# A change to a kernel

A Trainium2 kernel in raw Bass. Each change is traced through the code before it is run; then its result is given, and at the end why.

## The inputs

From the reference program:

~~~python
kernel_name = 'mk_prb_d2_jaxref_r8_f5e472'
~~~

The reference program's inputs, by name, type and shape:

~~~text
L0_attn_x: float32 [4, 1024, 128]
L0_attn_w_ln_z: float32 [128, 128]
L0_attn_b_ln_z: float32 [128]
L0_attn_w_dt: float32 [128, 128]
L0_attn_b_dt: float32 [128]
L0_attn_w_y: float32 [128, 128]
L0_attn_b_y: float32 [128]
L0_attn_w_yact: float32 [128, 128]
L0_attn_b_yact: float32 [128]
L0_attn_h0: float32 [128]
L0_attn_w_fc: float32 [512, 128]
L0_attn_b_fc: float32 [512]
L0_attn_w_fcact: float32 [512, 128]
L0_attn_b_fcact: float32 [512]
L0_attn_w_out: float32 [128, 512]
L0_attn_b_out: float32 [128]
L0_attn_g_sio: float32 [128]
L0_attn_g_ffn: float32 [128]
L0_ffn_kernel: bfloat16 [128, 128]
L0_ffn_input_scale: float32 [1]
L0_ffn_kernel_scale: float32 [1]
L0_ffn_bias: bfloat16 [128]
L1_attn_wq: float32 [128, 128]
L1_attn_w_down: float32 [128, 64]
L1_attn_wk_up: float32 [64, 128]
L1_attn_wv_up: float32 [64, 128]
L1_attn_wo: float32 [128, 128]
L1_ffn_Wg: float32 [8, 128, 512]
L1_ffn_Wu: float32 [8, 128, 512]
L1_ffn_Wd: float32 [8, 512, 128]
~~~

## The kernel

This version passes the check below. Parts that the changes do not touch are left out, as marked.

~~~python
from contextlib import ExitStack
import numpy as np
import concourse.bass as bass
from concourse import mybir
F32 = mybir.dt.float32
F16 = mybir.dt.float16
BF16 = mybir.dt.bfloat16
U32 = mybir.dt.uint32
ALU = mybir.AluOpType
ACT = mybir.ActivationFunctionType
AX = mybir.AxisListType
P = 128
B, T = 4, 1024
NT = T // P
HT = NT // 2
HALF = T // 2
FF0 = 4
NE, FE = 8, 4
SLOTS = NE * FE * 2
LAT = 64
H, D = 16, 8
G = 4
NG = H // G
PAGE = 32
LN_EPS, RMS_EPS = 1e-5, 1e-6
SCALE = float(1.0 / np.sqrt(np.float32(D)))
FIXED_ROW, MASK_ROW, MAX_ROW = 3 * D, 32, 96
S_ROWS, ST_ROWS = 96, 98
BIG = 60000.0
W_Z, W_DT, W_Y, W_YACT, W_FC, W_FCACT, W_OUT, NW0 = 0, 1, 2, 3, 4, 8, 12, 16
(V_BZ, V_BDT, V_BY, V_BYACT, V_H0, V_GSIO, V_GFFN, V_BOUT, V_SIN, V_SK, V_BFC) = range(11)
V_BFCACT, NV_IN = V_BFC + FF0, V_BFC + 2 * FF0
V_NBDT, V_RIN, V_RK, V_SC, NV = (NV_IN + i for i in range(5))
STATS1, RSTD1, XR, XN, XB, AMAX, QUANT0 = 0, 1, 2, 4, 6, 6, 7
B_IN, SCAN, SCALES, H_LO = 9, 10, 10, 12
# ... lines 36 to 38 left out
USES = [(4, "xrT0 xrT1"), (5, "z0 z1"), (8, "dt0 dt1"), (9, "yact0 yact1"), (10, "qT0"), (11, "y80"), (13, "y0 y1"),
# ... lines 40 to 43 left out
PE_USES = {}
# ... lines 45 to 47 left out
S_USES = [[(0, 0, 128, 0), (2, 0, 384, 128)], [(1, 0, 256, 0), (5, 512, 256, 256)],
          [(4, 512, 128, 0), (6, 512, 384, 128)], [(3, 0, 512, 0)], [(4, 0, 512, 0)], [(5, 0, 512, 0)],
          [(6, 0, 512, 0)], [(7, 0, 512, 0)], [(7, 512, 512, 0)]]
NS = G * len(S_USES)
assert sum(S0_SLOTS.values()) == NS
SETS = [[0], [1, 7], [2, 6], [3, 5], [4]]
def columns(j):
    return T - P * j
PACKS = []
# ... lines 57 to 61 left out
        for _h in range(0, G, 2):
            PACKS.append((_p, _h // 2, [(_h, 4, 0), (_h + 1, 4, columns(4))]))
NPACK = len(PACKS)
WHERE = {(h, j): (place, col) for _, place, items in PACKS for h, j, col in items}
PIECES = [[(j, c) for j in js for c in range(2) if P * j < HALF * (c + 1)] for js in SETS]
PV_BEHIND = {4 * p + 5 + i: [(0, p, i)] for p in range(3) for i in range(len(PIECES[p]))}
PV_BEHIND[16], PV_BEHIND[17] = [(0, 3, 0)], [(0, 3, 1), (0, 3, 2)]
PV_BEHIND[0] = [(1, 4, 0)]
assert [len(pieces) for pieces in PIECES] == [2, 3, 3, 3, 1]
MAX0_SLOT = 62
S_TAIL = [2, 2, 2, 2]
S_BEFORE = 4
S_BEHIND0 = [2, 2, 2, 2, 2, 2, 2, 2, 2, 2, 2, 2, 2, 2, 0, 0, 0, 0]
S_BEHIND = [2]*16 + [0, 0]
OUT_BEHIND, MAX_BEHIND, PO_BEHIND, FIN_BEHIND = 4, 16, 1, 2
EARLY = 2
LAG = 4
UNITS = [2, 3, 4, 12, 13, 14, 15, 16] * 2 + [33, 34, 36, 37, 38, 39, 40, 41]
UNITS_BEHIND = {}
for _u, _slot in enumerate(sorted(UNITS)):
    UNITS_BEHIND.setdefault(_slot, []).append(_u)
assert S_BEFORE + sum(S_BEHIND) == NS and sum(S_TAIL) + sum(S_BEHIND0) == NS
FRONT = [use for s in sorted(PE_USES) for use in PE_USES[s]]
S0 = [("s", 0, u) for u in range(NS)]
MAX0 = [("s", 0, NS), ("s", 0, NS + 1)]
S1 = [("s", 1, u) for u in range(sum(S_TAIL))]
FIN = [("fin", 0), ("fin", 1)]
def s_uses(g, k):
    before, behind = (sum(S_TAIL), S_BEHIND0) if g == 0 else (S_BEFORE, S_BEHIND)
    first = before + sum(behind[:k])
    return range(0 if k == 0 and g > 0 else first, first + behind[k])
def attention_order(fin):
    order = []
    for g in range(NG):
# ... lines 96 to 105 left out
BEFORE = FRONT + S0 + MAX0 + S1 + attention_order(False)
CYCLE = FRONT + S0 + MAX0 + S1 + attention_order(True)
LAST = FIN
assert len(BEFORE) % 2 == 0 and len(CYCLE) % 2 == 0
READER = {"xrT": ("xrT_lo", 2), "z": ("sz_ready", 2), "dt": ("a_ready", 2), "yact": ("yact_ready", 2),
# ... lines 111 to 115 left out
def read_by(n, use):
    kind = use[0]
    if kind == "s":
        _, g, u = use
        if u >= NS:
            return "maxrow_ready", 2 * NG * n + 2 * g + u - NS + 1
        return "scores_read", NS * (NG * n + g) + u + 1
    if kind == "o":
        return "att_ready", 2 * NG * n + 2 * use[1] + use[2] + 1
    name, per = READER[kind]
    return name, per * n + use[1] + (2 if kind in ("q", "qs") else 0) + 1
def position(n, use):
    if use[0] == "fin":
        return (LAST if isinstance(n, int) and n == B - 1 else CYCLE), n
    if isinstance(n, int) and n == 0:
        return BEFORE, None
    return CYCLE, n - 1
FEATURE = np.array([D * (G * g + h) + d for g in range(NG) for d in range(D) for h in range(G)])
def rope_tables():
    inv = 1.0 / 10000.0 ** (np.arange(0, D, 2, dtype=np.float32) / D)
    ang = np.outer(np.arange(T, dtype=np.float32), inv)
    d = FEATURE % D
    sign = np.where(d % 2 == 0, np.float32(-1), np.float32(1))[:, None]
    cos, sin = (f(ang).astype(np.float32).T[d // 2] for f in (np.cos, np.sin))
    return np.ascontiguousarray(cos), np.ascontiguousarray(sin * sign)
def fixed_rows():
    page = np.arange(T) // PAGE
    rows = np.arange(T // PAGE)[:, None]
    q, k = (np.zeros((n - FIXED_ROW, T), np.float16) for n in (MAX_ROW, ST_ROWS))
    at = slice(MASK_ROW - FIXED_ROW, MASK_ROW - FIXED_ROW + T // PAGE)
    q[at] = np.where(page[None] == rows, BIG, 0.0)
    k[at] = np.where(page[None] > rows, -BIG, 0.0)
    k[MAX_ROW - FIXED_ROW:] = 1.0
    return q, k
def build(nc, x, vecs, w0_in, w1_in, w1u_in, wf_in, k8, bias8, c_ident, c_cos, c_sin, c_maskq, c_maskk, out):
    with ExitStack() as ctx:
        def sb(name, shape, dt=F32):
            return ctx.enter_context(nc.sbuf_tensor(name, shape, dt))
        def ps(name, shape, dt=F32):
            return ctx.enter_context(nc.psum_tensor(name, shape, dt))
        sem = {}
# ... lines 157 to 169 left out
        ).split():
            sem[name] = ctx.enter_context(nc.semaphore(name))
# ... lines 172 to 179 left out
        WQ, WQS, WDN, WO = slice(0, 128), slice(128, 256), slice(256, 320), slice(320, 448)
        WK, WKS, WV = slice(0, 128), slice(128, 256), slice(256, 384)
# ... lines 182 to 202 left out
        x_nat = sb("x_nat", [P, NT, P])
# ... lines 204 to 210 left out
        y8 = tmp[:, 0, 0:HT * P // 2].bitcast(BF16).rearrange("p (t d) -> p t d", d=P)
# ... lines 212 to 222 left out
        QO = [sb(f"qo{i}", [P, G, T], F16) for i in range(3)]
        KO = [sb(f"ko{i}", [P, G, T], F16) for i in range(3)]
# ... lines 225 to 238 left out
        y_out = x1
# ... lines 240 to 244 left out
        ring = [ps(f"ring{i}", [P, HALF]) for i in range(2)]
        ring16 = [r[:].bitcast(F16) for r in ring]
        HC = [slice(0, HALF), slice(HALF, T)]
        def tiles(c):
            return slice(HT * c, HT * c + HT)
        def index_and_before(n, use):
            order, cycle = position(n, use)
            i = order.index(use)
            before = i // 2
            if cycle is not None:
                before = before + len(BEFORE) // 2 + cycle * (len(CYCLE) // 2)
            return order, i, before
        def tail_uses(i):
            return range(sum(S_TAIL[:i]), sum(S_TAIL[:i + 1]))
        def filled(b, g):
            return (2 if g % 3 == 0 else 1) * b + g // 3 + 1
        def s0_uses(s):
            first = sum(m for t, m in S0_SLOTS.items() if t < s)
            return range(first, first + S0_SLOTS.get(s, 0))
        def bank(n, use):
            return index_and_before(n, use)[1] % 2
        def wait_full(eng, n, use):
            _, i, before = index_and_before(n, use)
            eng.wait_ge(ring_full[i % 2], before + 1)
        def wait_free(eng, n, use):
            order, i, _ = index_and_before(n, use)
            if order is BEFORE and i < 2:
                return
            if i >= 2:
                last = order[i - 2]
                m = n if order is LAST else n + (use[0] == "fin") - (last[0] == "fin")
            else:
                last = CYCLE[len(CYCLE) - 2 + i]
                m = n if use[0] == "fin" else n - 1
            name, value = read_by(m, last)
            eng.wait_ge(sem[name], value)
        block = ctx.enter_context(nc.Block())
        @block.sync
        def _(sp):
            def load_x(n):
                sp.dma_start(x_nat[:], x[bass.ds(n, 1)].rearrange("b (t p) d -> p (b t) d", p=P)
                             ).then_inc(sem["x_loaded"], 16)
# ... lines 287 to 297 left out
            def stage_unit(u):
                if u >= 4:
                    sp.wait_ge(sem["wf_lo"], u - 3)
                sp.dma_start(stage[u % 4], wf_in[:, u, :]).then_inc(w_staged[u % 4], 16)
# ... lines 302 to 308 left out
            def scatter(b, g, parts="kq"):
                i = g % 3
                rows = slice(D * G * g, D * G * (g + 1))
                for part in parts:
                    operand, rotated, order = (KO, kh, (0, 1, 0)) if part == "k" else (QO, qh, (0, 0, 1))
                    for at, which in enumerate(order):
                        sp.dma_start(operand[i][D * at:D * at + D, :, :], rotated[rows, which, :]).then_inc(qk_loaded[i], 16)
            def put_max(b, g):
                sp.wait_ge(sem["maxrow_ready"], 2 * NG * b + 2 * g + 2)
                for s in range(2):
                    sp.dma_start(QO[g % 3][MAX_ROW + s:MAX_ROW + s + 1, :, :], maxrow[:, s, :]).then_inc(max_loaded[g % 3], 16)
            def first_groups(n):
                for part in "kq":
                    for half in ("hi", "lo"):
                        sp.wait_ge(sem[f"{part}_{half}"], 2 * n + 2)
                    scatter(n, 0, part)
                for g in (1, 2):
                    scatter(n, g)
            def attention(b, fin):
                put_max(b, 0)
                if fin:
                    sp.wait_ge(sem["up_full"], SLOTS * b)
                for name in ("xT_hi", "xT_lo"):
                    sp.wait_ge(sem[name], 2 * b + 2)
                sp.dma_start(exT[:], xT[:]).then_inc(sem["handed_over"], 16)
                if fin:
                    store(b - 1)
                put_max(b, 1)
                sp.wait_ge(sem["st_full"], NPACK * (NG * b + 1))
                scatter(b, 3)
                put_max(b, 2)
                put_max(b, 3)
            def store(b):
                for c in range(2):
                    sp.wait_ge(sem["y_ready"], 2 * b + c + 1)
                    sp.dma_start(out[bass.ds(b, 1)].rearrange("b (t p) d -> p (b t) d", p=P)[:, tiles(c), :],
                                 y_out[:, tiles(c), :]).then_inc(sem["stored"], 16)
            first_groups(0)
            attention(0, False)
# ... lines 348 to 355 left out
        STEPS = 7
        @block.gpsimd
        def _(pool):
            nc.gpsimd.memset(ln_eps[:], LN_EPS)
            nc.gpsimd.memset(rms_eps[:], RMS_EPS)
            nc.gpsimd.memset(neg_half[:], -0.5).then_inc(sem["half_made"], 1)
            pool.wait_ge(sem["half_made"], 1)
            def weights(u):
                pool.wait_ge(sem["wf_hi"], u + 1)
                nc.gpsimd.tensor_tensor(wf[:, u, 1, :], stage[u % 4], wf[:, u, 0, :], ALU.subtract).then_inc(sem["wf_lo"], 1)
            def chain(n, first):
                count = [first]
                def link(ins):
                    ins.then_inc(sem["pool_steps"], 1)
                    count[0] += 1
                    pool.wait_ge(sem["pool_steps"], STEPS * n + count[0])
                return link
            MEAN, VAR = mv[:, :, 0], mv[:, :, 1]
            def rstd1(n):
                pool.wait_ge(sem["stats1"], n + 1)
                link = chain(n, 0)
                link(nc.gpsimd.tensor_tensor(st[:, 0, :], VAR, ln_eps[:], ALU.add))
                link(nc.gpsimd.tensor_tensor(st[:, 2, :], st[:, 0, :], rms_eps[:], ALU.mult))
                link(nc.gpsimd.tensor_tensor(st[:, 1, :], st[:, 2, :], VAR, ALU.add))
                nc.gpsimd.tensor_tensor(st[:, 3, :], st[:, 1, :], neg_half[:], ALU.pow).then_inc(sem["ln1_ready"], 1)
            def rstd2(n):
                pool.wait_ge(sem["stats2"], n + 1)
                link = chain(n, 3)
                link(nc.gpsimd.tensor_tensor(st[:, 0, :], MEAN, MEAN, ALU.mult))
                link(nc.gpsimd.tensor_tensor(st[:, 1, :], st[:, 0, :], VAR, ALU.add))
                link(nc.gpsimd.tensor_tensor(st[:, 0, :], st[:, 1, :], rms_eps[:], ALU.add))
                nc.gpsimd.tensor_tensor(st[:, 4, :], st[:, 0, :], neg_half[:], ALU.pow).then_inc(sem["r2_ready"], 1)
            def rstd3(n):
                pool.wait_ge(sem["stats3"], n + 1)
                link = chain(n, 6)
                link(nc.gpsimd.tensor_tensor(st[:, 0, :], VAR, ln_eps[:], ALU.add))
                nc.gpsimd.tensor_tensor(st[:, 5, :], st[:, 0, :], neg_half[:], ALU.pow).then_inc(sem["ln2_ready"], 1)
            def front(n, s):
                if s == RSTD1:
                    rstd1(n)
                if s == RSTD1 + 2:
                    nc.gpsimd.tensor_tensor(st[:, 2, :], st[:, 0, :], neg_half[:], ALU.pow).then_inc(sem["ln1_ready"], 1)
                if s == RSTD2:
                    rstd2(n)
                if s == RSTD3:
                    rstd3(n)
                for name, i in PE_USES.get(s - 1, ()):
                    if name in ("ks", "qs"):
                        hi, lo, dst = ("k_hi", "k_lo", kh) if name == "ks" else ("q_hi", "q_lo", qh)
                        pool.wait_ge(sem[hi], 2 * n + i + 1)
                        nc.gpsimd.tensor_tensor(dst[:, 1, HC[i]], misc[:, i, :], dst[:, 0, HC[i]], ALU.subtract
                                                ).then_inc(sem[lo], 1)
                    if name == "fc":
                        f, c = i // 2, i % 2
                        pool.wait_ge(sem["hid_hi"], 2 * FF0 * n + i + 1)
                        nc.gpsimd.tensor_tensor(hid[:, f, T + HALF * c:T + HALF * c + HALF], hid32[i % 2],
                                                hid[:, f, HALF * c:HALF * c + HALF], ALU.subtract).then_inc(sem["hid_lo"], 1)
            def expert_lo(b, s):
                pool.wait_ge(sem["e_hi"], SLOTS * b + s + 1)
                nc.gpsimd.tensor_tensor(e_lo[s % 5], h32[s % 3], e_hi[s % 5], ALU.subtract).then_inc(sem["e_lo"], 1)
            def experts(b, more):
                for s in range(SLOTS + 1):
                    if s:
                        expert_lo(b, s - 1)
                    if more and s < SLOTS:
                        front(b + 1, s)
# ... lines 422 to 429 left out
        def _(pe):
            def three(o, whi, wlo, xhi, xlo, start, stop, inc=None):
                nc.tensor.matmul(o, whi, xhi, start=start, stop=False)
                nc.tensor.matmul(o, whi, xlo, start=False, stop=False)
                mm = nc.tensor.matmul(o, wlo, xhi, start=False, stop=stop)
                if inc is not None:
                    mm.then_inc(inc, 1)
            def turn(n, use, src, idt, dst=None):
                wait_free(pe, n, use)
                i = bank(n, use)
                r = (dst or ring)[i]
                for t in range(HT):
                    mm = nc.tensor.transpose(r[:, P * t:P * t + P], src(HT * use[-1] + t), idt)
                mm.then_inc(ring_full[i], 1)
            def product(n, use, w, at, xs, c, rows=P, m=P):
                wait_free(pe, n, use)
                i = bank(n, use)
                three(ring[i][0:m, :], w[0:rows, 0, at], w[0:rows, 1, at], xs[0:rows, 0, HC[c]],
                      xs[0:rows, 1, HC[c]], True, True, ring_full[i])
            def w0block(at):
                return w0[:, :, at, :]
# ... lines 451 to 530 left out
            def maxima(b, g):
                pe.wait_ge(sem["max_steps"], 3 * (NG * b + g + 1))
                for s in range(2):
                    use = ("s", g, NS + s)
                    wait_free(pe, b, use)
                    i = bank(b, use)
                    nc.tensor.transpose(ring16[i][0:G * NT, 0:P], mhl[:, s, :], ident16[:]).then_inc(ring_full[i], 1)
            def front(n, s):
                for use in PE_USES.get(s, ()):
                    front_use(n, use)
            def first_scores(n, s, i):
                for u in s0_uses(s)[i:i + 1]:
                    scores(n, 0, u)
            def first_maxima(n, s):
                if s == MAX0_SLOT:
                    maxima(n, 0)
# ... lines 547 to 582 left out
            def output(b, g):
                for c in range(2):
                    pe.wait_ge(sem["po_ready"], 2 * (NG * b + g) + c + 1)
                    turn(b, ("o", g, c), lambda t: po[:, P * t:P * t + P], ident[:])
            def finish(b):
                for c in range(2):
                    pe.wait_ge(sem["fT_ready"], 2 * b + c + 1)
                    turn(b, ("fin", c), lambda t: fT[:, P * t:P * t + P], ident[:])
            def attention(b, fin):
                for g in range(NG):
                    for k in range(NPACK):
                        pieces = [(g - back, p, i) for back, p, i in PV_BEHIND.get(k, ()) if g >= back]
                        uses = list(s_uses(g, k)) if g + 1 < NG else []
                        if k == 0 and g > 0:
                            for u in uses[:S_BEFORE]:
                                scores(b, g + 1, u)
                            uses = uses[S_BEFORE:]
                        for step in range(max(len(uses), 1 + len(pieces))):
                            if step < len(uses):
                                scores(b, g + 1, uses[step])
                            if step == 0:
                                pack(b, g, k)
                            elif step <= len(pieces):
                                times_v(b, *pieces[step - 1])
                        if k == OUT_BEHIND and g > 0:
                            output(b, g - 1)
                        if k == FIN_BEHIND and g == 0 and fin:
                            finish(b - 1)
                        if k == MAX_BEHIND and g + 1 < NG:
                            maxima(b, g + 1)
                times_v(b, NG - 1, len(SETS) - 1, 0)
                gate_up(b, 0)
                output(b, NG - 1)
                gate_up(b, 1)
                pe.wait_ge(sem["att_ready"], 2 * NG * (b + 1))
                for c in range(2):
                    turn(b, ("attT", c), lambda t: att[:, t, :], ident[:])
                for c in range(2):
                    pe.wait_ge(sem["attT_lo"], 2 * b + c + 1)
                    three(acc[c][:], w1[:, 0, WO], w1[:, 1, WO], attT[:, 0, HC[c]], attT[:, 1, HC[c]], True, False)
                    for t in range(HT):
                        nc.tensor.matmul(acc[c][:, P * t:P * t + P], x2[:, HT * c + t, :], ident[:], start=False, stop=False)
            def unit(s):
                return s // (2 * FE), s // 2 % FE, s % 2
# ... lines 627 to 641 left out
            def down(b, s):
                e, f, c = unit(s)
                pe.wait_ge(sem["e_lo"], SLOTS * b + s + 1)
                ws = slice(P * f, P * f + P)
                three(acc[c][:], wf[:, 3 * e + 2, 0, ws], wf[:, 3 * e + 2, 1, ws], e_hi[s % 5], e_lo[s % 5],
                      False, s >= SLOTS - 2, sem["down_done"])
            def experts(b, more):
                for s in range(SLOTS + LAG):
                    if s < SLOTS:
                        if s >= EARLY:
                            gate_up(b, s, b + 1 if more else None)
                        if more:
                            front(b + 1, s)
                            first_scores(b + 1, s, 1)
                    if s >= LAG:
                        down(b, s - LAG)
                    if more and s < SLOTS:
                        first_scores(b + 1, s, 2)
                        first_maxima(b + 1, s)
                    if more and s >= SLOTS:
                        for u in tail_uses(s - SLOTS):
                            scores(b + 1, 1, u)
# ... lines 664 to 681 left out
        def _(act):
            act.wait_ge(sem["w0_loaded"], 2 * 16)
            for i in range(2):
                nc.scalar.activation(w0[:, 0, 8 * i:8 * i + 8, :].rearrange("p a b -> p (a b)"), w0nat[:, T * i:T * i + T],
                                     ACT.Copy).then_inc(sem["w0_hi"], 1)
            act.wait_ge(sem["w1_loaded"], 2 * 16)
            nc.scalar.activation(w1[:, 0, :], w1nat, ACT.Copy).then_inc(sem["w1_hi"], 1)
            nc.scalar.activation(w1u[:, 0, :], w1unat, ACT.Copy).then_inc(sem["w1_hi"], 1)
            act.wait_ge(sem["vec_loaded"], 16)
            act.wait_ge(sem["vec_steps"], 1)
            def vcol(i):
                return vec[:, i:i + 1]
            def hi_of(n, use, dst, name, scale=1.0, rows=P):
                wait_full(act, n, use)
                nc.scalar.activation(dst[0:rows, 0, HC[use[1]]], ring[bank(n, use)][0:rows, :], ACT.Copy,
                                     scale=scale).then_inc(sem[name], 1)
            def front_use(n, use):
# ... lines 699 to 702 left out
                elif name == "z":
                    if isinstance(n, int) and c == 0:
                        act.wait_ge(sem["w0_lo"], 2)
                    wait_full(act, n, use)
                    nc.scalar.activation(sz[:, HC[c]], r[:], ACT.Sigmoid, bias=vcol(V_BZ)).then_inc(sem["sz_ready"], 1)
                elif name == "dt":
                    wait_full(act, n, use)
                    nc.scalar.activation(sdt[:, HC[c]], r[:], ACT.Sigmoid, bias=vcol(V_BDT)).then_inc(sem["sdt_ready"], 1)
                    nc.scalar.activation(a_dec[:, HC[c]], r[:], ACT.Sigmoid, scale=-1.0,
                                         bias=vcol(V_NBDT)).then_inc(sem["a_ready"], 1)
                elif name == "yact":
                    wait_full(act, n, use)
                    nc.scalar.activation(sy[:, HC[c]], r[:], ACT.Silu, bias=vcol(V_BYACT)).then_inc(sem["yact_ready"], 1)
                elif name == "qT":
                    wait_full(act, n, use)
                    nc.scalar.activation(qT[:, HC[c]], ring16[bank(n, use)][:, 0:HALF], ACT.Copy).then_inc(sem["qT_ready"], 1)
                elif name == "xr2T":
                    hi_of(n, use, xrT, "xr2T_hi", vcol(V_GFFN))
                elif name == "fcact":
                    if c >= 2:
                        act.wait_ge(sem["hid_ready"], 2 * FF0 * n + c - 1)
                    wait_full(act, n, use)
                    nc.scalar.activation(gated[:, c % 2, :], r[:], ACT.Silu,
                                         bias=vcol(V_BFCACT + c // 2)).then_inc(sem["fcact_ready"], 1)
                elif name == "out":
                    wait_full(act, n, use)
                    nc.scalar.activation(oT[:, HC[c]], r[:], ACT.Identity, bias=vcol(V_BOUT)).then_inc(sem["oT_ready"], 1)
                elif name == "xT":
# ... lines 731 to 733 left out
                elif name == "v":
                    wait_full(act, n, use)
                    nc.scalar.activation(v1[:, tiles(c), :, 0:D], r[:].rearrange("p (t h d) -> p t h d", t=HT, h=H),
                                         ACT.Copy).then_inc(sem["v_ready"], 1)
            def front_hi(n, use):
                name, c = use
                if name == "fc":
                    act.wait_ge(sem["hid_ready"], 2 * FF0 * n + c + 1)
                    nc.scalar.activation(hid[:, c // 2, HALF * (c % 2):HALF * (c % 2) + HALF], hid32[c % 2],
                                         ACT.Copy).then_inc(sem["hid_hi"], 1)
                elif name in ("ks", "qs"):
                    which, dst = ("k_hi", kh) if name == "ks" else ("q_hi", qh)
                    act.wait_ge(sem["rot_ready"], 4 * n + (0 if name == "ks" else 2) + c + 1)
                    nc.scalar.activation(dst[:, 0, HC[c]], misc[:, c, :], ACT.Copy).then_inc(sem[which], 1)
            def front(n, s):
                for use in PE_USES.get(s, ()):
                    front_use(n, use)
                for use in PE_USES.get(s - 1, ()):
                    front_hi(n, use)
                if s == SCAN + 1:
                    act.wait_ge(sem["h_ready"], n + 1)
                    nc.scalar.activation(h_hl[:, 0, :], hT, ACT.Copy).then_inc(sem["h_hi"], 1)
            def weights(u):
                act.wait_ge(w_staged[u % 4], 16 * (u // 4 + 1))
                nc.scalar.activation(wf[:, u, 0, :], stage[u % 4], ACT.Copy).then_inc(sem["wf_hi"], 1)
            def copy_out(b, g):
                act.wait_ge(sem["pv_done"], len(SETS) * (NG * b + g + 1))
                for c in range(2):
                    nc.scalar.activation(po[:, HC[c]], acc[c][:], ACT.Copy).then_inc(sem["po_ready"], 1)
            def finish(b):
                for c in range(2):
                    act.wait_ge(sem["down_done"], SLOTS * b + SLOTS - 1 + c)
                    nc.scalar.activation(fT[:, HC[c]], acc[c][:], ACT.Copy).then_inc(sem["fT_ready"], 1)
            def attention(b, fin):
                if fin:
                    finish(b - 1)
                for g in range(NG):
                    for k in range(NPACK):
                        p, place, items = PACKS[k]
                        n = sum(columns(j) for _, j, _ in items)
                        buf = (len(SETS) * g + p) % 2
                        if place == 0 and (g > 0 or p >= 2):
                            act.wait_ge(sem["pv_done"], len(SETS) * (NG * b + g) + p - 1)
                        act.wait_ge(sem["st_full"], NPACK * (NG * b + g) + k + 1)
                        nc.scalar.activation(probs[:, buf, place, 0:n], pair[k % 2][:, 0:n], ACT.Exp,
                                             scale=SCALE).then_inc(sem["exp_done"], 1)
                        if k == PO_BEHIND and g > 0:
                            copy_out(b, g - 1)
                copy_out(b, NG - 1)
                expert_silu(b, 0)
                for c in range(2):
                    use = ("attT", c)
                    wait_full(act, b, use)
                    nc.scalar.activation(attT[:, 0, HC[c]], ring[bank(b, use)][:], ACT.Copy).then_inc(sem["attT_hi"], 1)
            def expert_silu(b, s):
                if s >= 2:
                    act.wait_ge(sem["h32_ready"], SLOTS * b + s - 1)
                act.wait_ge(sem["gate_full"], SLOTS * b + s + 1)
                nc.scalar.activation(sg[:, s % 2, :], pair[0][:, HC[s % 2]], ACT.Silu).then_inc(sem["silu_ready"], 1)
            def expert_hi(b, s):
                if s >= 5:
                    act.wait_ge(sem["down_done"], SLOTS * b + s - 4)
                act.wait_ge(sem["h32_ready"], SLOTS * b + s + 1)
                nc.scalar.activation(e_hi[s % 5], h32[s % 3], ACT.Copy).then_inc(sem["e_hi"], 1)
            def experts(b, more):
                for s in range(SLOTS + 1):
                    if 1 <= s < SLOTS:
                        expert_silu(b, s)
                    if s:
                        expert_hi(b, s - 1)
                    if more and s < SLOTS:
                        front(b + 1, s)
            for s in range(SLOTS):
                front(0, s)
                for u in UNITS_BEHIND.get(s, ()):
                    weights(u)
            attention(0, False)
            with act.Fori(0, B - 1) as b:
                experts(b, True)
                attention(b + 1, True)
            experts(B - 1, False)
            finish(B - 1)
        @block.vector
        def _(dve):
            def col(i):
                return vec[:, i:i + 1]
            nc.vector.memset(v1[:, :, :, D:D + 1], 1.0).then_inc(sem["v_ones"], 1)
            for z in acc:
                ins = nc.vector.memset(z[:], 0.0)
            ins.then_inc(sem["outs_made"], 1)
            dve.wait_ge(sem["vec_loaded"], 16)
            dve.wait_ge(sem["ident_loaded"], 16)
            nc.vector.tensor_copy(ident16[:], ident[:])
            nc.vector.tensor_scalar(col(V_NBDT), col(V_BDT), -1.0, None, ALU.mult)
            nc.vector.reciprocal(col(V_RIN), col(V_SIN))
            nc.vector.reciprocal(col(V_RK), col(V_SK))
            nc.vector.tensor_tensor(col(V_SC), col(V_SIN), col(V_SK), ALU.mult).then_inc(sem["vec_steps"], 1)
            dve.wait_ge(sem["vec_steps"], 1)
            def quantise(dst, src, rcp, shape, step, parts=(0, 1)):
                v, m = (tmp[:, i, 0:shape[0] * shape[1]] for i in range(2))
                v3 = v.rearrange("p (a b) -> p a b", b=shape[1])
                m3 = m.rearrange("p (a b) -> p a b", b=shape[1])
                if 0 in parts:
                    step(nc.vector.tensor_scalar(v3, src, rcp, None, ALU.mult))
                    step(nc.vector.tensor_scalar(m.bitcast(U32), v.bitcast(U32), 0x7F800000, None, ALU.bitwise_and))
                    step(nc.vector.tensor_scalar(m, m, 2.0 ** -6, 1.5 * 2.0 ** 20, ALU.max, ALU.mult))
                if 1 in parts:
                    step(nc.vector.tensor_tensor(v, v, m, ALU.add))
                    return nc.vector.tensor_tensor(dst, v3, m3, ALU.subtract)
            def weights_lo():
                for i in range(2):
                    dve.wait_ge(sem["w0_hi"], i + 1)
                    nc.vector.tensor_tensor(w0[:, 1, 8 * i:8 * i + 8, :].rearrange("p a b -> p (a b)"),
                                            w0nat[:, T * i:T * i + T],
                                            w0[:, 0, 8 * i:8 * i + 8, :].rearrange("p a b -> p (a b)"),
                                            ALU.subtract).then_inc(sem["w0_lo"], 1)
                dve.wait_ge(sem["w1_hi"], 2)
                nc.vector.tensor_tensor(w1[:, 1, :], w1nat, w1[:, 0, :], ALU.subtract).then_inc(sem["w1_lo"], 1)
                nc.vector.tensor_tensor(w1u[:, 1, :], w1unat, w1u[:, 0, :], ALU.subtract).then_inc(sem["w1_lo"], 1)
            def quantise_kernel():
                count = [1]
                def link(ins):
                    ins.then_inc(sem["vec_steps"], 1)
                    count[0] += 1
                    dve.wait_ge(sem["vec_steps"], count[0])
# ... lines 859 to 864 left out
                link(quantise(k8q[:].rearrange("p (a b) -> p a b", a=1), k8b[:].rearrange("p (a b) -> p a b", a=1),
                              col(V_RK), (1, P), link))
                nc.vector.tensor_tensor(k8q[:], k8q[:], big, ALU.add).then_inc(sem["kq_ready"], 1)
                dve.wait_ge(sem["kq_ready"], 1)
            def lo_of(n, use, dst, hi, name, scale=1.0, rows=P):
                c = use[1]
                dve.wait_ge(sem[hi], 2 * n + c + 1)
                nc.vector.scalar_tensor_tensor(dst[0:rows, 1, HC[c]], ring[bank(n, use)][0:rows, :], scale,
                                               dst[0:rows, 0, HC[c]], ALU.mult, ALU.subtract).then_inc(sem[name], 1)
            def row_stats(src, half):
                for t in range(HT * half, HT * half + HT):
                    ins = nc.vector.bn_stats(raw6[:, t, :], src[:, t, :])
                return ins
            def aggregate(rows, name, n):
                dve.wait_ge(sem[rows], n + 1)
                dve.sem_inc(sem["rows_counted"], 1)
                for t in range(NT):
                    ins = nc.vector.bn_aggr(mv[:, t, :], raw6[:, t, :])
                ins.then_inc(sem[name], 1)
            QSTEPS = 8
            def centred(dst, src, scale_row, half):
                for t in range(HT * half, HT * half + HT):
                    ins = nc.vector.tensor_scalar(dst[:, t, :], src[:, t, :], mv[:, t, 0:1], st[:, scale_row, t:t + 1],
                                                  ALU.subtract, ALU.mult)
                return ins
            def quantise_half(n, half, part):
                k = [4 * half + 3 * part]
                def step(ins):
                    ins.then_inc(sem["quant_steps"], 1)
                    k[0] += 1
                    dve.wait_ge(sem["quant_steps"], QSTEPS * n + k[0])
                last = quantise(qb[:, tiles(half), :], xb[:, tiles(half), :], col(V_RIN), (HT, P), step, (part,))
                if part:
                    last.then_inc(sem["q_ready"], 1)
            def scale_of_tokens(n):
                dve.wait_ge(sem["amax_ready"], n + 1)
                nc.vector.tensor_scalar(amax[:], amax[:], col(V_RIN), 464.0, ALU.mult, ALU.is_gt).then_inc(sem["sc_ready"], 1)
                dve.wait_ge(sem["sc_ready"], 3 * n + 1)
                nc.vector.tensor_scalar(amax[:], amax[:], 3e38, 3e38, ALU.mult, ALU.mult).then_inc(sem["sc_ready"], 1)
                dve.wait_ge(sem["sc_ready"], 3 * n + 2)
                nc.vector.tensor_scalar(sc_tok[:], amax[:], 0.0, col(V_SC), ALU.mult, ALU.add).then_inc(sem["sc_ready"], 1)
            def front_use(n, use):
                name, c = use
                r = ring[bank(n, use)]
                r3 = r[:].rearrange("p (t d) -> p t d", d=P)
                if name == "xrT":
                    lo_of(n, use, xrT, "xrT_hi", "xrT_lo", col(V_GSIO))
                elif name == "y8":
                    wait_full(dve, n, use)
                    dve.wait_ge(sem["sc_ready"], 3 * n + 3)
                    if c == 1:
                        dve.wait_ge(sem["x_y8_ready"], 2 * n + 1)
                    for t in range(HT):
                        ins = nc.vector.tensor_scalar(y8[:, t, :], r[:, P * t:P * t + P],
                                                      sc_tok[:, HT * c + t:HT * c + t + 1], None, ALU.mult)
                    ins.then_inc(sem["y8_read"], 1)
                    dve.wait_ge(sem["y8_read"], 2 * n + c + 1)
                    nc.vector.tensor_tensor(y8, y8, bias_bc[:].rearrange("p (o d) -> p o d", o=1).to_broadcast([P, HT, P]),
                                            ALU.add).then_inc(sem["y8_ready"], 1)
                    dve.wait_ge(sem["y8_ready"], 2 * n + c + 1)
                    nc.vector.tensor_tensor(x_nat[:, tiles(c), :], x_nat[:, tiles(c), :], y8, ALU.add
                                            ).then_inc(sem["x_y8_ready"], 1)
                elif name == "y":
                    wait_full(dve, n, use)
                    dve.wait_ge(sem["yact_ready"], 2 * n + c + 1)
                    nc.vector.scalar_tensor_tensor(yT[:, HC[c]], r[:], col(V_BY), sy[:, HC[c]],
                                                   ALU.add, ALU.mult).then_inc(sem["yT_ready"], 1)
                elif name == "ynat":
                    wait_full(dve, n, use)
                    nc.vector.tensor_tensor(x1[:, tiles(c), :], r3, xn[:, tiles(c), :], ALU.add).then_inc(sem["x1_ready"], 1)
                elif name == "xr2T":
                    lo_of(n, use, xrT, "xr2T_hi", "xr2T_lo", col(V_GFFN))
                elif name == "fc":
                    if c >= 2:
                        dve.wait_ge(sem["hid_lo"], 2 * FF0 * n + c - 1)
                    dve.wait_ge(sem["fcact_ready"], 2 * FF0 * n + c + 1)
                    wait_full(dve, n, use)
                    nc.vector.scalar_tensor_tensor(hid32[c % 2], r[:], col(V_BFC + c // 2), gated[:, c % 2, :],
                                                   ALU.add, ALU.mult).then_inc(sem["hid_ready"], 1)
                elif name == "onat":
                    wait_full(dve, n, use)
                    nc.vector.tensor_tensor(x2[:, tiles(c), :], r3, x1[:, tiles(c), :], ALU.add).then_inc(sem["onat_read"], 1)
                    dve.wait_ge(sem["onat_read"], 2 * n + c + 1)
                    dve.wait_ge(sem["x_y8_ready"], 2 * n + c + 1)
                    nc.vector.tensor_tensor(x2[:, tiles(c), :], x2[:, tiles(c), :], x_nat[:, tiles(c), :],
                                            ALU.add).then_inc(sem["x2_ready"], 1)
                elif name == "xT":
                    lo_of(n, use, xT, "xT_hi", "xT_lo")
# ... lines 953 to 960 left out
                elif name in ("ks", "qs"):
# ... lines 962 to 967 left out
                    dve.wait_ge(sem["rope2"], j + 1)
                    nc.vector.tensor_tensor(misc[:, c, :], tmp[:, 0, :], tmp[:, 1, :], ALU.add).then_inc(sem["rot_ready"], 1)
            def half_of(s, first):
                return s - first if s in (first, first + 1) else None
            def front(n, s):
                if s == STATS1:
                    dve.wait_ge(sem["x_loaded"], 16 * n + 16)
                    row_stats(x_nat, 0)
                    row_stats(x_nat, 1).then_inc(sem["rows1"], 1)
                if s == RSTD1:
                    aggregate("rows1", "stats1", n)
                if (half := half_of(s, XR)) is not None:
                    dve.wait_ge(sem["ln1_ready"], 2 * n + 1)
                    centred(xr, x_nat, 3, half).then_inc(sem["xr_ready"], 1)
                if s == H_LO:
                    dve.wait_ge(sem["h_hi"], n + 1)
# ... lines 984 to 988 left out
                if s == SCAN:
                    dve.wait_ge(sem["b_ready"], 2 * n + 2)
                    dve.wait_ge(sem["a_ready"], 2 * n + 2)
                    nc.vector.tensor_tensor_scan(hT, a_dec, sz, col(V_H0), ALU.mult, ALU.add).then_inc(sem["h_ready"], 1)
                if (half := half_of(s, XR2)) is not None:
                    dve.wait_ge(sem["r2_ready"], n + 1)
# ... lines 995 to 1002 left out
                if (half := half_of(s, XN)) is not None:
                    dve.wait_ge(sem["ln1_ready"], 2 * n + 2)
                    centred(xn, x_nat, 2, half).then_inc(sem["xn_ready"], 1)
                if s == XB:
                    dve.wait_ge(sem["xn_ready"], 2 * n + 2)
# ... lines 1008 to 1022 left out
                if (part := half_of(s, QUANT1)) is not None:
                    dve.wait_ge(sem["x_y8_ready"], 2 * n + 1)
                    quantise_half(n, 1, part)
                if (half := half_of(s, STATS3)) is not None:
# ... lines 1027 to 1032 left out
            def first_scores(n, s, places):
                for u in s0_uses(s)[places]:
                    scores(n, 0, u)
                    if u == NS - 1:
                        maxima_steps(n, 0)
                if s == MAX0_SLOT and places.stop is None:
                    maxima_rows(n, 0)
# ... lines 1040 to 1055 left out
            def maxima_steps(b, g):
                m = mx[g % 2]
                done = 3 * (NG * b + g)
                dve.wait_ge(sem["scores_read"], NS * (NG * b + g + 1))
                nc.vector.tensor_tensor(m[:, :, 4:8], m[:, :, 4:8], m[:, :, 8:12], ALU.max).then_inc(sem["max_steps"], 1)
                dve.wait_ge(sem["max_steps"], done + 1)
                parts = [mhl[:, s, :].rearrange("p (h i) -> p h i", h=G) for s in range(2)]
                nc.vector.tensor_scalar(parts[0], m[:, :, 0:8], -1.0, None, ALU.mult).then_inc(sem["max_steps"], 1)
                dve.wait_ge(sem["max_steps"], done + 2)
                nc.vector.scalar_tensor_tensor(parts[1], m[:, :, 0:8], -1.0, parts[0], ALU.mult, ALU.subtract
                                               ).then_inc(sem["max_steps"], 1)
            def maxima_rows(b, g):
                for s in range(2):
                    use = ("s", g, NS + s)
                    wait_full(dve, b, use)
                    if s == 0 and not (isinstance(b, int) and b == 0 and g == 0):
                        before = (g - 1) % NG
                        dve.wait_ge(max_loaded[before % 3], 32 * (filled(b, before) if g else 2 * b))
                    nc.vector.tensor_copy(maxrow[:, s, :], ring16[bank(b, use)][0:G * NT, 0:P]).then_inc(sem["maxrow_ready"], 1)
            def output(b, g):
                if g == 0 and not isinstance(b, int):
                    dve.wait_ge(sem["stored"], 32 * b)
                for c in range(2):
                    use = ("o", g, c)
                    no = 2 * (NG * b + g) + c
                    r = ring[bank(b, use)][:].rearrange("p (t h r) -> p t h r", t=HT, h=G)
                    wait_full(dve, b, use)
                    nc.vector.reciprocal(rden[:, c], r[:, :, :, D]).then_inc(sem["rden_ready"], 1)
                    dve.wait_ge(sem["rden_ready"], no + 1)
                    nc.vector.tensor_tensor(att[:, tiles(c), 32 * g:32 * g + 32].rearrange("p t (h d) -> p t h d", h=G),
                                            r[:, :, :, 0:D],
                                            rden[:, c].rearrange("p t (h o) -> p t h o", o=1).to_broadcast([P, HT, G, D]),
                                            ALU.mult).then_inc(sem["att_ready"], 1)
            def finish(b):
                for c in range(2):
                    use = ("fin", c)
                    wait_full(dve, b, use)
                    nc.vector.tensor_copy(y_out[:, tiles(c), :], ring[bank(b, use)][:].rearrange("p (t d) -> p t d", d=P)
                                          ).then_inc(sem["y_ready"], 1)
            def attention(b, fin):
                for g in range(NG):
                    for k in range(NPACK):
                        if g + 1 < NG:
                            for u in s_uses(g, k):
                                scores(b, g + 1, u)
                                if u == NS - 1:
                                    maxima_steps(b, g + 1)
                        if k == OUT_BEHIND and g > 0:
                            output(b, g - 1)
                        if k == FIN_BEHIND and g == 0 and fin:
                            finish(b - 1)
                    if g + 1 < NG:
                        maxima_rows(b, g + 1)
                output(b, NG - 1)
                for c in range(2):
                    dve.wait_ge(sem["attT_hi"], 2 * b + c + 1)
                    nc.vector.tensor_tensor(attT[:, 1, HC[c]], ring[bank(b, ("attT", c))][:], attT[:, 0, HC[c]], ALU.subtract
                                            ).then_inc(sem["attT_lo"], 1)
            def expert_gated(b, s):
                if s >= 3:
                    dve.wait_ge(sem["e_lo"], SLOTS * b + s - 2)
                dve.wait_ge(sem["silu_ready"], SLOTS * b + s + 1)
                dve.wait_ge(sem["up_full"], SLOTS * b + s + 1)
                nc.vector.tensor_tensor(h32[s % 3], pair[1][:, HC[s % 2]], sg[:, s % 2, :], ALU.mult).then_inc(sem["h32_ready"], 1)
            def experts(b, more):
                for s in range(SLOTS):
                    if more:
                        first_scores(b + 1, s, slice(0, 1))
                    expert_gated(b, s)
                    if more:
                        front(b + 1, s)
                        first_scores(b + 1, s, slice(1, None))
                if more:
                    for u in range(sum(S_TAIL)):
                        scores(b + 1, 1, u)
            for s in range(SLOTS):
                front(0, s)
                first_scores(0, s, slice(0, None))
                if s == 1:
                    weights_lo()
                if s == 3:
                    quantise_kernel()
            for u in range(sum(S_TAIL)):
                scores(0, 1, u)
            attention(0, False)
            with dve.Fori(0, B - 1) as b:
                experts(b, True)
                attention(b + 1, True)
            experts(B - 1, False)
            finish(B - 1)
def stacked(blocks):
    return np.ascontiguousarray(np.concatenate(blocks, axis=1))
def kernel(**inputs):
    import concourse.bacc as bacc
    from concourse.bass_utils import run_bass_kernel_spmd
    nc = bacc.Bacc("TRN2", target_bir_lowering=False, num_devices=1)
    a = {name: np.asarray(v) for name, v in inputs.items()}
    cos, sin = rope_tables()
    maskq, maskk = fixed_rows()
    def att0(name):
        return a[f"L0_attn_{name}"]
    def spread(v):
        return np.broadcast_to(v, (P,))
    vectors = [att0(n) for n in ("b_ln_z", "b_dt", "b_y", "b_yact", "h0", "g_sio", "g_ffn", "b_out")]
    vectors += [spread(a["L0_ffn_input_scale"]), spread(a["L0_ffn_kernel_scale"])]
    vectors += list(att0("b_fc").reshape(FF0, P)) + list(att0("b_fcact").reshape(FF0, P))
    w0 = [att0(n).T for n in ("w_ln_z", "w_dt", "w_y", "w_yact")]
    w0 += [att0(n)[P * f:P * f + P].T for n in ("w_fc", "w_fcact") for f in range(FF0)]
    w0 += [att0("w_out")[:, P * f:P * f + P].T for f in range(FF0)]
    partner = FEATURE ^ 1
    wq, wk = a["L1_attn_wq"], a["L1_attn_wk_up"]
    experts = np.stack([a["L1_ffn_Wg"], a["L1_ffn_Wu"],
                        a["L1_ffn_Wd"].reshape(NE, FE, P, P).transpose(0, 2, 1, 3).reshape(NE, P, FE * P)], axis=1)
    arrays = {
        "x": a["L0_attn_x"], "vecs": np.stack(vectors, axis=1), "w0_in": stacked(w0),
        "w1_in": stacked([wq[:, FEATURE], wq[:, partner], a["L1_attn_w_down"], a["L1_attn_wo"]]),
        "w1u_in": stacked([wk[:, FEATURE], wk[:, partner], a["L1_attn_wv_up"]]),
        "wf_in": experts.reshape(3 * NE, P, FE * P).transpose(1, 0, 2),
        "k8": a["L0_ffn_kernel"], "bias8": a["L0_ffn_bias"],
        "c_ident": np.eye(P, dtype=np.float32), "c_cos": cos, "c_sin": sin, "c_maskq": maskq, "c_maskk": maskk}
    arrays = {name: np.ascontiguousarray(v) for name, v in arrays.items()}
    args = [nc.dram_tensor(n, v.shape, mybir.dt.from_np(v.dtype), kind="ExternalInput").ap() for n, v in arrays.items()]
    y = nc.dram_tensor("y", (B, T, P), F32, kind="ExternalOutput").ap()
    build(nc, *args, y)
    r = run_bass_kernel_spmd(nc, [arrays], core_ids=[0])
    return r.results[0]["y"]
~~~

## The check

Each version is built for the chip and then run in the instruction-level simulator with its race detector on. The run must end, and the outputs must be finite and agree with the reference within bounds. A version can fail by a data race, a semaphore race, a deadlock, NaN or inf, wrong values, a read of memory that it has not written, or a refusal by the build. The simulator fills memory that was never written with NaN and refuses most reads of bytes that still belong to an earlier tile.

## Change 1, to the kernel above

~~~diff
--- before.py
+++ after.py
@@ -74,6 +74,7 @@
 S_BEHIND0 = [2, 2, 2, 2, 2, 2, 2, 2, 2, 2, 2, 2, 2, 2, 0, 0, 0, 0]
 S_BEHIND = [2]*16 + [0, 0]
 OUT_BEHIND, MAX_BEHIND, PO_BEHIND, FIN_BEHIND = 4, 16, 1, 2
+RESULT_BEHIND = 3
 EARLY = 2
 LAG = 4
 UNITS = [2, 3, 4, 12, 13, 14, 15, 16] * 2 + [33, 34, 36, 37, 38, 39, 40, 41]
@@ -400,6 +401,10 @@
                 if s == RSTD3:
                     rstd3(n)
                 for name, i in PE_USES.get(s - 1, ()):
+                    if name == "y8":
+                        pool.wait_ge(sem["y8_ready"], 2 * n + i + 1)
+                        nc.gpsimd.tensor_tensor(x_nat[:, tiles(i), :], x_nat[:, tiles(i), :], y8, ALU.add
+                                                ).then_inc(sem["x_y8_ready"], 1)
                     if name in ("ks", "qs"):
                         hi, lo, dst = ("k_hi", "k_lo", kh) if name == "ks" else ("q_hi", "q_lo", qh)
                         pool.wait_ge(sem[hi], 2 * n + i + 1)
@@ -760,6 +765,12 @@
                 act.wait_ge(sem["pv_done"], len(SETS) * (NG * b + g + 1))
                 for c in range(2):
                     nc.scalar.activation(po[:, HC[c]], acc[c][:], ACT.Copy).then_inc(sem["po_ready"], 1)
+            def result(b):
+                for c in range(2):
+                    use = ("fin", c)
+                    wait_full(act, b, use)
+                    nc.scalar.activation(y_out[:, tiles(c), :], ring[bank(b, use)][:].rearrange("p (t d) -> p t d", d=P),
+                                         ACT.Copy).then_inc(sem["y_ready"], 1)
             def finish(b):
                 for c in range(2):
                     act.wait_ge(sem["down_done"], SLOTS * b + SLOTS - 1 + c)
@@ -779,6 +790,8 @@
                                              scale=SCALE).then_inc(sem["exp_done"], 1)
                         if k == PO_BEHIND and g > 0:
                             copy_out(b, g - 1)
+                        if k == RESULT_BEHIND and g == 0 and fin:
+                            result(b - 1)
                 copy_out(b, NG - 1)
                 expert_silu(b, 0)
                 for c in range(2):
@@ -813,6 +826,7 @@
                 attention(b + 1, True)
             experts(B - 1, False)
             finish(B - 1)
+            result(B - 1)
         @block.vector
         def _(dve):
             def col(i):
@@ -921,9 +935,6 @@
                     dve.wait_ge(sem["y8_read"], 2 * n + c + 1)
                     nc.vector.tensor_tensor(y8, y8, bias_bc[:].rearrange("p (o d) -> p o d", o=1).to_broadcast([P, HT, P]),
                                             ALU.add).then_inc(sem["y8_ready"], 1)
-                    dve.wait_ge(sem["y8_ready"], 2 * n + c + 1)
-                    nc.vector.tensor_tensor(x_nat[:, tiles(c), :], x_nat[:, tiles(c), :], y8, ALU.add
-                                            ).then_inc(sem["x_y8_ready"], 1)
                 elif name == "y":
                     wait_full(dve, n, use)
                     dve.wait_ge(sem["yact_ready"], 2 * n + c + 1)
@@ -1086,12 +1097,6 @@
                                             r[:, :, :, 0:D],
                                             rden[:, c].rearrange("p t (h o) -> p t h o", o=1).to_broadcast([P, HT, G, D]),
                                             ALU.mult).then_inc(sem["att_ready"], 1)
-            def finish(b):
-                for c in range(2):
-                    use = ("fin", c)
-                    wait_full(dve, b, use)
-                    nc.vector.tensor_copy(y_out[:, tiles(c), :], ring[bank(b, use)][:].rearrange("p (t d) -> p t d", d=P)
-                                          ).then_inc(sem["y_ready"], 1)
             def attention(b, fin):
                 for g in range(NG):
                     for k in range(NPACK):
@@ -1102,8 +1107,6 @@
                                     maxima_steps(b, g + 1)
                         if k == OUT_BEHIND and g > 0:
                             output(b, g - 1)
-                        if k == FIN_BEHIND and g == 0 and fin:
-                            finish(b - 1)
                     if g + 1 < NG:
                         maxima_rows(b, g + 1)
                 output(b, NG - 1)
@@ -1142,7 +1145,6 @@
                 experts(b, True)
                 attention(b + 1, True)
             experts(B - 1, False)
-            finish(B - 1)
 def stacked(blocks):
     return np.ascontiguousarray(np.concatenate(blocks, axis=1))
 def kernel(**inputs):
~~~

### Trace

1. Diff, hunk by hunk.
 - New constant `RESULT_BEHIND = 3`.
 - Pool `front`: for a `y8` use of slot s-1, waits `y8_ready`, adds `y8` into `x_nat[:, tiles(i), :]`, increments `x_y8_ready`.
 - Scalar: new `result(b)`. It waits for ring use `("fin", c)`, copies the PSUM bank to `y_out` (which is `x1`) and increments `y_ready`.
 - Scalar `attention`: calls `result(b - 1)` at k == 3, g == 0, after that k's exp. `result(B - 1)` is added after the last `finish`.
 - Vector: the `y8_ready` self-wait and the `x_nat` add are removed.
 - Vector: `finish` and its two calls are removed.

2. Operands of the Pool add. `x_nat` is fp32 SBUF, `y8` is a bf16 view of `tmp`, and both have shape [128, 4, 128]. The Trainium skill's GPSIMD reference bars PSUM, and nothing here is in PSUM. `y8` is written by the Vector bias add, whose `.then_inc(sem["y8_ready"], 1)` is what Pool waits for: 2n+1, then 2n+2.

3. Can Vector overwrite `y8` while Pool still reads it?
 - After half 0, the next printed writers are the `quantise_half(n, 1, part)` calls and y8 half 1. Both keep `wait_ge(sem["x_y8_ready"], 2 * n + 1)`.
 - After half 1, `onat` c=1 waits for 2n+2, and the rotation writes of `tmp` need x2, so they come later.
 - Some Vector front lines are left out and are not guessed at. The printed writers are closed.

4. Readers and writers of `x_nat`. `centred(xn, x_nat, ...)` ran at slots 4 and 5, and Vector waits `xn_ready` 2n+2 at XB, well before y80 at slot 11. The final use, `x2 + x_nat`, waits `x_y8_ready` at 2n+c+1 for its own half. The waits of `load_x` in the loop are left out. The incrementer of `x_y8_ready` is now Pool alone, so no two engines feed it.

5. Could Pool's lag of one slot block Vector? y80 is in slot 11, so Pool adds at s=12, after `expert_lo(b, 11)`. That needs `e_hi` of 11 from Scalar at s=12, which needs `h32_ready` of 11. Vector issues `expert_gated(b, 11)` before `front` of slot 11, so the increment is already available. `rstd2` needs rows from y at slot 13 or later, so it cannot sit ahead of this add. No cycle appears in the printed lines.

6. `result` operands. Scalar may read PSUM and write SBUF, and both are fp32 with matching [128, 4, 128] views. In the loop, the readers of `x1` just before it are Vector's front ops. `onat` reads it before `x2_ready`, and Scalar later consumes the xT ring use made from x2, so those reads are behind it. The store waits `y_ready` 2b+c+1. The next `ynat` write stays behind Vector's `wait_ge(sem["stored"], 32 * b)` in `output(b, 0)`, which remains. Memory ordering of `y_out` therefore closes.

7. Where does PE need the fin banks back? In `attention(b, True)`, g=0:
 - k=0, 1, 2: two scores and one pack each. After k=2, `finish(b - 1)` turns fin0 and fin1 into the two ring banks.
 - k=3: `s_uses(0, 3)` gives first = 8 + 6 = 14, so uses 14 and 15 of group 1. At step 0 the code is `scores(b, g + 1, uses[step])` and only then `if step == 0: pack(b, g, k)`.
 The ring order therefore runs ..., fin0, fin1, s14, s15. The body of `attention_order` is left out, but it has to follow this printed issue order for the `ring_full` counts to match.

8. What does s14 wait for? `wait_free` takes `last = order[i - 2]`, which is fin0, with `m = n + 0 - 1 = n - 1`. The reader entry for fin is in a left-out line; the only increment made after a fin read is `y_ready`, with value 2(b-1)+1. The body of `scores` is left out too. Yet `read_by` treats "s" uses as ring uses with indices, and `maxima` shows the same `wait_free` call. Without it, s14 would overwrite fin0's bank unread.

9. When does Scalar give that increment? At k=3 it runs `act.wait_ge(sem["st_full"], NPACK * (NG * b + g) + k + 1)`, which is base + 4, then the exp, then `result(b - 1)`. The `pack` body is left out. The count is fixed by SP's `wait_ge(sem["st_full"], NPACK * (NG * b + 1))` after group 0 and by one pack call per k, so it is one increment per pack. After PE's k=0, 1, 2 the value is base + 3. The fourth comes from `pack(b, 0, 3)`.

10. Does the circle close? Take b=1, the first `Fori` trip.
 - `y_ready` is 0, since no result has been written.
 - PE stands at s14 needing `y_ready` >= 1, with pack 3 behind it on the same queue.
 - Scalar stands at k=3 needing `st_full` = 72 + 4 = 76 (NPACK is 18, the length of `S_BEHIND`), with `result(0)` behind that wait. `st_full` stays at 75.
 The Trainium skill's TensorE page lets only LDWEIGHTS be pulled ahead, and matmuls stay in program order. The Scalar queue is strict FIFO. Neither side can pass the other. Vector's old `finish` sat at k=2 and waited on no exp, so this edge is new.

11. Other engines in that state: Vector waits `ring_full` for s14, and SP waits `y_ready` 1 in `store(0)`. Neither can release PE.

12. The tail `result(B - 1)`. It uses LAST, after `finish(B - 1)` on the same engine; PE's tail lines are left out. It has no later exp in front of it and would be harmless, but it is not reached.

13. Weighing. The Pool move closes on `x_y8_ready` waits. The Scalar move closes for memory, but its place behind exp 3 makes a cycle: PE s14, then `y_ready`, then Scalar exp 3, then `st_full`, then PE pack 3. It is met on every schedule in the first loop trip. The remaining doubt is only the unseen bodies of `scores` and `pack`. The forecast is a deadlock.

Verdict before the run: it deadlocks (chance of passing: 6 in 100).

### Result

The version deadlocked.

~~~text
DeadlockException: Deadlock detected!
simulate(): machine quiescent with 11 timeline(s) still parked — deadlock:
  Core 0: PE waits for ACT, ACT waits for PE.
  The program has branches, so an instruction said to be still to come may never run.
  Core 0: PE is stuck at I-3558 (Matmult, kernel.py:533): y_ready (Sem210) is 0 and must be >= 1. ACT I-6531 (Activation, kernel.py:772) would add 1, but comes 2 instructions after I-6527, where ACT is stuck; 3 more instructions would add to it.
  Core 0: ACT is stuck at I-6527 (Activation, kernel.py:789): st_full (Sem194) is 75 and must be >= 76. PE I-3508 (Matmult, kernel.py:563) adds 1 on each pass of its loop, and PE is stuck in that loop at I-3558; 71 more instructions would add to it.
  Core 0: DVE is stuck at I-8889 (TensorReduce, kernel.py:1065): ring_full0 (Sem132) is 160 and must be >= 161. PE I-2132 (Matmult, kernel.py:447) adds 1 on each pass of its loop, and PE is stuck in that loop at I-3558; 108 more instructions would
~~~

## Trying a fix

Steps 7 to 10 already found this fault: PE's `scores` wait for `y_ready` >= 1 precedes the pack that ACT's `st_full` >= 76 needs (75 reached). The DVE line is cut. The repair must place `result(b - 1)` before exp 3, hence `RESULT_BEHIND = 2`, matching `FIN_BEHIND`.

~~~diff
--- before.py
+++ after.py
@@ -75,5 +75,5 @@
 S_BEHIND = [2]*16 + [0, 0]
 OUT_BEHIND, MAX_BEHIND, PO_BEHIND, FIN_BEHIND = 4, 16, 1, 2
-RESULT_BEHIND = 3
+RESULT_BEHIND = 2
 EARLY = 2
 LAG = 4
~~~

At k=2 ACT needs only `st_full` base + 3, which packs 0 to 2 give. PE then issues `finish(b - 1)`, whose `fT_ready` ACT gave before its first exp, so `result` can raise `y_ready` before s14 and s15 need it. No count or buffer changes. The remaining risk is a second fault in the Pool add: left-out Vector lines may write `tmp` while Pool reads `y8`, or the quantise wait may sit too early. The printed waits make both unlikely. Chance of passing: 86 in 100.

The patched version passed the check.

The run confirms that with `result(b - 1)` at k=2 the version ends with correct outputs; the patched version was not run on a chip. The patch cures the fault and keeps both moves of the change. It gives up one order: exp 3 of group 0 now queues behind the two result copies. The "must" above is too strict: PE's `finish` behind pack 3, with the order of uses in `attention_order` moved to match, should also break the circle, but that was not run and the body of `attention_order` is left out. `RESULT_BEHIND` still repeats the value of `FIN_BEHIND` by hand. The Pool hunk was not tested alone.

## Why change 1 failed

The rule comes from the code and the message: a Scalar increment that PE needs must not stand behind a Scalar wait that only a later PE instruction can meet. Before the change, Vector's `finish` at k=2 released the banks with no wait on exp 3 ahead of it.

A chip would hang too. These are plain semaphore waits, the Trainium skill's TensorE page keeps matmuls in program order, and it makes the Scalar queue strict FIFO.

The trace in hindsight. The trace's forecast of a deadlock was right, and steps 7 to 10 decided it. Steps 7, 8 and 9 leaned on the left-out bodies of `attention_order`, `scores` and `pack` and on the left-out reader entry for fin; the message settles that PE waits on `y_ready` there and that ACT's missing count comes from PE. Step 13 was too narrow in calling the bodies of `scores` and `pack` the only remaining doubt. Steps 3 and 4 left unseen `tmp` writers and the loop's `load_x` waits open; the patched version keeps the Pool move, so in the simulator they raise no fault. Step 11's claim about SP is not shown in the printed part of the message.

To carry over. When a bank's release moves to another engine, list the waits queued ahead of it there, and check that the producer can meet each one without first refilling that bank.
